# Double-buffering of the scatter's slot and token index tiles in the attention block's routing stage

A Trainium2 kernel in raw Bass, reviewed for correctness before it was run.

## The reference

~~~python
import numpy as np
import jax
import jax.numpy as jnp
def _softmax(x, axis=-1):
    return jax.nn.softmax(x, axis=axis)
def _gelu(x):
    return jax.nn.gelu(x, approximate=True)
def _silu(x):
    return jax.nn.silu(x)
def _sigmoid(x):
    return jax.nn.sigmoid(x)
def _layernorm(x, axis=-1, eps=1e-05):
    m = jnp.mean(x, axis=axis, keepdims=True)
    v = jnp.var(x, axis=axis, keepdims=True)
    return (x - m) / jnp.sqrt(v + eps)
def _scatter_add(tgt, idx, src, axis=0):
    return tgt.at[idx].add(src)
def _segment_sum(src, seg, n):
    return jax.ops.segment_sum(src, seg, n)
kernel_name = 'mk_seq_postln_d1_jaxref_r4_c0cd9e'
def setup_inputs(seed: int=0):
    np.random.seed(seed)
    _w = jnp.asarray
    def _L0_attn_setup():
        import jax, jax.numpy as jnp
        import numpy as np
        DIM = 256
        N_HEADS = 16
        HEAD_DIM = DIM // N_HEADS
        B, T = (2, 512)
        ROPE_THETA = 32.0
        EPS = 1e-06
        def precompute_freqs_1d(dim, seq_len, theta):
            freqs = theta ** (-jnp.arange(0, dim, 2, dtype=jnp.float32) / dim)
            t = jnp.arange(seq_len, dtype=jnp.float32)
            ang = t[:, None] * freqs[None, :]
            return (jnp.cos(ang), jnp.sin(ang))
        def _rms_norm(t, w):
            var = jnp.mean(t * t, axis=-1, keepdims=True)
            return t * jax.lax.rsqrt(var + EPS) * w
        def _rope(q, k, cos, sin):
            cos = cos[None, None]
            sin = sin[None, None]
            q1, q2 = jnp.split(q, 2, axis=-1)
            k1, k2 = jnp.split(k, 2, axis=-1)
            q_out = jnp.concatenate([q1 * cos - q2 * sin, q2 * cos + q1 * sin], axis=-1)
            k_out = jnp.concatenate([k1 * cos - k2 * sin, k2 * cos + k1 * sin], axis=-1)
            return (q_out, k_out)
        key = jax.random.key(seed)
        k1, k2, k3, k4, k5 = jax.random.split(key, 5)
        x = jax.random.normal(k1, (B, T, DIM), dtype=jnp.float32)
        w_qkv = jax.random.normal(k2, (3 * DIM, DIM), dtype=jnp.float32) * DIM ** (-0.5)
        w_proj = jax.random.normal(k3, (DIM, DIM), dtype=jnp.float32) * DIM ** (-0.5)
        q_norm_w = 1.0 + 0.1 * jax.random.normal(k4, (HEAD_DIM,), dtype=jnp.float32)
        k_norm_w = 1.0 + 0.1 * jax.random.normal(k5, (HEAD_DIM,), dtype=jnp.float32)
        return {'x': x, 'w_qkv': w_qkv, 'w_proj': w_proj, 'q_norm_w': q_norm_w, 'k_norm_w': k_norm_w}
    _L0_attn_in = _L0_attn_setup()
    def _L0_ffn_setup():
        import jax, jax.numpy as jnp
        import numpy as np
        D, H, O, E, TOPK = (256, 1024, 256, 8, 2)
        B, S = (4, 256)
        key = jax.random.key(seed)
        ks = jax.random.split(key, 12)
        std = 0.02
        return {'hidden_states': jax.random.normal(ks[0], (B, S, D), dtype=jnp.float32), 'norm_weight': jnp.ones((D,), dtype=jnp.float32), 'router_w': jax.random.normal(ks[1], (E, D), dtype=jnp.float32) * std, 'sw1': jax.random.normal(ks[2], (D, H), dtype=jnp.float32) * (1.0 / np.sqrt(D)), 'sb1': jnp.zeros((H,), dtype=jnp.float32), 'sw2': jax.random.normal(ks[3], (H, O), dtype=jnp.float32) * (1.0 / np.sqrt(H)), 'sb2': jnp.zeros((O,), dtype=jnp.float32), 'ew1': jax.random.normal(ks[4], (E, D, H), dtype=jnp.float32) * (1.0 / np.sqrt(D)), 'eb1': jnp.zeros((E, H), dtype=jnp.float32), 'ew2': jax.random.normal(ks[5], (E, H, O), dtype=jnp.float32) * (1.0 / np.sqrt(H)), 'eb2': jnp.zeros((E, O), dtype=jnp.float32)}
    _L0_ffn_in = _L0_ffn_setup()
    _d = {'L0_attn_x': _L0_attn_in['x'], 'L0_attn_w_qkv': _L0_attn_in['w_qkv'], 'L0_attn_w_proj': _L0_attn_in['w_proj'], 'L0_attn_q_norm_w': _L0_attn_in['q_norm_w'], 'L0_attn_k_norm_w': _L0_attn_in['k_norm_w'], 'L0_ffn_norm_weight': _L0_ffn_in['norm_weight'], 'L0_ffn_router_w': _L0_ffn_in['router_w'], 'L0_ffn_sw1': _L0_ffn_in['sw1'], 'L0_ffn_sb1': _L0_ffn_in['sb1'], 'L0_ffn_sw2': _L0_ffn_in['sw2'], 'L0_ffn_sb2': _L0_ffn_in['sb2'], 'L0_ffn_ew1': _L0_ffn_in['ew1'], 'L0_ffn_eb1': _L0_ffn_in['eb1'], 'L0_ffn_ew2': _L0_ffn_in['ew2'], 'L0_ffn_eb2': _L0_ffn_in['eb2']}
    _x0 = _d['L0_attn_x']
    _d['L0_attn_x'] = jax.random.normal(jax.random.fold_in(jax.random.key(seed), 1), (8, 512, 256), dtype=_x0.dtype)
    del _x0
    return _d
def reference(L0_attn_x, L0_attn_w_qkv, L0_attn_w_proj, L0_attn_q_norm_w, L0_attn_k_norm_w, L0_ffn_norm_weight, L0_ffn_router_w, L0_ffn_sw1, L0_ffn_sb1, L0_ffn_sw2, L0_ffn_sb2, L0_ffn_ew1, L0_ffn_eb1, L0_ffn_ew2, L0_ffn_eb2):
    def _L0_attn_ref(x, w_qkv, w_proj, q_norm_w, k_norm_w):
        import jax, jax.numpy as jnp
        import numpy as np
        DIM = 256
        N_HEADS = 16
        HEAD_DIM = DIM // N_HEADS
        B, T = (2, 512)
        ROPE_THETA = 32.0
        EPS = 1e-06
        def precompute_freqs_1d(dim, seq_len, theta):
            freqs = theta ** (-jnp.arange(0, dim, 2, dtype=jnp.float32) / dim)
            t = jnp.arange(seq_len, dtype=jnp.float32)
            ang = t[:, None] * freqs[None, :]
            return (jnp.cos(ang), jnp.sin(ang))
        def _rms_norm(t, w):
            var = jnp.mean(t * t, axis=-1, keepdims=True)
            return t * jax.lax.rsqrt(var + EPS) * w
        def _rope(q, k, cos, sin):
            cos = cos[None, None]
            sin = sin[None, None]
            q1, q2 = jnp.split(q, 2, axis=-1)
            k1, k2 = jnp.split(k, 2, axis=-1)
            q_out = jnp.concatenate([q1 * cos - q2 * sin, q2 * cos + q1 * sin], axis=-1)
            k_out = jnp.concatenate([k1 * cos - k2 * sin, k2 * cos + k1 * sin], axis=-1)
            return (q_out, k_out)
        Bc, Tc, C = x.shape
        scale = HEAD_DIM ** (-0.5)
        qkv = x @ w_qkv.T
        qkv = qkv.reshape(Bc, Tc, 3, N_HEADS, HEAD_DIM).transpose(2, 0, 3, 1, 4)
        q, k, v = (qkv[0], qkv[1], qkv[2])
        q = _rms_norm(q, q_norm_w)
        k = _rms_norm(k, k_norm_w)
        cos, sin = precompute_freqs_1d(HEAD_DIM, Tc, ROPE_THETA)
        q, k = _rope(q, k, cos, sin)
        attn = jnp.einsum('bhqd,bhkd->bhqk', q, k) * scale
        causal = jnp.triu(jnp.ones((Tc, Tc), dtype=bool), k=1)
        attn = jnp.where(causal, -jnp.inf, attn)
        attn = jax.nn.softmax(attn, axis=-1)
        out = jnp.einsum('bhqk,bhkd->bhqd', attn, v)
        out = out.transpose(0, 2, 1, 3).reshape(Bc, Tc, C)
        return out @ w_proj.T
    def _L0_ffn_ref(hidden_states, norm_weight, router_w, sw1, sb1, sw2, sb2, ew1, eb1, ew2, eb2):
        import jax, jax.numpy as jnp
        import numpy as np
        D, H, O, E, TOPK = (256, 1024, 256, 8, 2)
        B, S = (4, 256)
        b, s, d = hidden_states.shape
        var = jnp.mean(jnp.square(hidden_states), axis=-1, keepdims=True)
        normed = hidden_states * jax.lax.rsqrt(var + 1e-08) * norm_weight
        shared = jnp.maximum(normed @ sw1 + sb1, 0.0) @ sw2 + sb2
        flat = normed.reshape(-1, d)
        T = flat.shape[0]
        probs = jax.nn.sigmoid(flat @ router_w.T)
        scores, idx = jax.lax.top_k(probs, TOPK)
        w = scores / (jnp.sum(scores, axis=-1, keepdims=True) + 1e-06)
        comb = jnp.zeros((T, E), dtype=flat.dtype)
        comb = comb.at[jnp.arange(T)[:, None], idx].add(w)
        h = jnp.maximum(jnp.einsum('td,edh->teh', flat, ew1) + eb1[None, :, :], 0.0)
        eo = jnp.einsum('teh,eho->teo', h, ew2) + eb2[None, :, :]
        routed = jnp.einsum('teo,te->to', eo, comb)
        return shared + routed.reshape(b, s, -1)
    x = L0_attn_x
    x = _layernorm(x + _L0_attn_ref(x, L0_attn_w_qkv, L0_attn_w_proj, L0_attn_q_norm_w, L0_attn_k_norm_w), axis=-1)
    x = _layernorm(x + _L0_ffn_ref(x, L0_ffn_norm_weight, L0_ffn_router_w, L0_ffn_sw1, L0_ffn_sb1, L0_ffn_sw2, L0_ffn_sb2, L0_ffn_ew1, L0_ffn_eb1, L0_ffn_ew2, L0_ffn_eb2), axis=-1)
    return x
_drawn_inputs = setup_inputs
def setup_inputs(seed=0):
    import zlib
    import numpy as np
    out = dict(_drawn_inputs(seed))
    spreads = {'L0_ffn_norm_weight': (1.0, 0.2),
     'L0_ffn_sb1': (0.0, 0.1),
     'L0_ffn_sb2': (0.0, 0.1),
     'L0_ffn_eb1': (0.0, 0.1),
     'L0_ffn_eb2': (0.0, 0.1)}
    factors = {}
    for name, (base, spread) in spreads.items():
        noise = np.random.default_rng([zlib.crc32(name.encode()), seed]).standard_normal(out[name].shape)
        drawn = base * np.exp(spread * noise) if base else spread * noise
        out[name] = jnp.asarray(drawn.astype(out[name].dtype))
    for name, factor in factors.items():
        out[name] = (out[name] * factor).astype(out[name].dtype)
    return out
~~~

## The kernel before

This version passed the check below.

Parts that the change does not touch are left out, as marked.

~~~python
from contextlib import ExitStack
import numpy as np
import concourse.bass as bass
from concourse import mybir
ALU = mybir.AluOpType
ACT = mybir.ActivationFunctionType
AX = mybir.AxisListType
F32 = mybir.dt.float32
F16 = mybir.dt.float16
BF16 = mybir.dt.bfloat16
I32 = mybir.dt.int32
U32 = mybir.dt.uint32
P = 128
NB, T, D = 8, 512, 256
NH, HD = 16, 16
NT = T // P
DC = D // P
NTOK = NB * T
NTILE = NTOK // P
ROPE_THETA = 32.0
RMS_EPS = 1e-6
LN_EPS = 1e-5
FFN_EPS = 1e-8
ATT_SCALE = HD ** -0.5
WS = 16.0
RS = 64.0
SEG = (0, 640, 1024, 512)
PW = 1280
NE, H = 8, 1024
HC = H // P
SHARED = NE
REGION = NTOK
TT = 256
TOPK = 2
N_SHARED = NTOK // TT
N_ROUTED = (TOPK * NTOK) // TT + NE - 1
N_TILES = N_ROUTED + N_SHARED
SPARE = NE * REGION
N_ROWS = SPARE + (NE - 1) * TT
N_CHUNKS = 4 * (NE + 1)
def rope_tables():
    freqs = np.float32(ROPE_THETA) ** (-np.arange(0, HD, 2, dtype=np.float32) / np.float32(HD))
    ang = np.arange(T, dtype=np.float32)[:, None] * freqs[None, :].astype(np.float32)
    return np.stack([np.cos(ang), np.sin(ang)], axis=1).astype(np.float32)
def pair(u):
    return slice(2 * u, 2 * u + 2)
# ... lines 47 to 49 left out
NPOS = 20
QK = (-28, -24, -20, -16)
ROPE = (-27, -23, -19, -15)
ROOT = (-21, -13)
QN = (-20, -18, -12, -10)
TR = (-14, -10, -6, -2)
V = (-12, 2)
AV = (6, 11, 16, 21)
NAT = (24, 26, 28, 30)
SPLIT_A = (27, 31)
AT = (32, 36)
PROJ = (34, 38)
NORMS = (35, 39)
XN_ROWS = (37, 41)
XN = (42, 48)
LG = (52,)
WEIGH = (54,)
RANK = (56,)
SCATTER = (58, 59, 61, 63)
STORE = (39, 43)
SPLIT_X = (-33,)
LOAD_XIN = (20,)
LOAD_XT = (-51,)
UNITS = tuple(range(NPOS))
CHUNK_AT, CHUNK_STEP = -17, 5
G_FIRST, G_LAST = -33, NPOS * (NB - 1) + 63
# ... lines 76 to 81 left out
BANKS = {
# ... lines 83 to 87 left out
def bank_order():
    nth = {}
    for bank, kinds in BANKS.items():
        jobs = sorted((NPOS * c + off, name, c, i) for name, offsets in kinds
                      for i, off in enumerate(offsets) if off is not None for c in range(NB))
        assert len({job[0] for job in jobs}) == len(jobs), bank
        for k, (_, name, c, i) in enumerate(jobs):
            nth[name, c, i] = k
    return nth
NTH = bank_order()
def attention_block(nc, a, S, keep):
    with ExitStack() as ctx:
        def sb(name, shape, dt):
            return ctx.enter_context(nc.sbuf_tensor(name, shape, dt))
        def ps(name, cols):
            return ctx.enter_context(nc.psum_tensor(name, [P, cols], F32))
# ... lines 104 to 112 left out
        ones_h = sb("ones_h", [P, P], F16)
        iota_i = sb("iota_i", [P, 2, NE], I32)
        iota_e = sb("iota_e", [P, 2, NE], F32)
        trig = sb("trig", [P, NT, 2, HD // 2], F32)
# ... lines 117 to 122 left out
        mhalf = sb("mhalf", [P, NH], F32)
        io_i = sb("io_i", [P, N_ROUTED + N_SHARED], I32)
        zeros_i = sb("zeros_i", [P, NE * REGION // P], I32)
        tokid = sb("tokid", [P, NTILE], I32)
        xTf = sb("xTf", [P, DC, T], F32)
        xTh = sb("xTh", [P, 2, 2, DC, T], F16)
# ... lines 129 to 145 left out
        spent = iter(range(0, 8 * PW, PW))
        def scratch(rows, *shape):
            c = next(spent)
            n = int(np.prod(shape))
            assert n <= PW
            flat = prob[:].rearrange("p g h c -> p (g h c)")[0:rows, c:c + n]
            letters = "abc"[:len(shape)]
            return flat.rearrange(f"p ({' '.join(letters)}) -> p {' '.join(letters)}", **dict(zip(letters, shape)))
        ge = scratch(P, NE, N_SHARED)
        io_f = scratch(P, N_ROUTED + N_SHARED)
        cum = scratch(P, 3, NE)
        upto = scratch(P, 2, NE, NE)
        past = scratch(1, 2, N_ROUTED, NE)
        te = scratch(1, 4, N_ROUTED)
        xin = sb("xin", [P, NT, D], F32)
        rcp = sb("rcp", [P, NT, NH], F32)
        an = sb("an", [P, 2, D], F32)
        anh = sb("anh", [P, NT, 2, D], F16)
        aT = sb("aT", [P, 2, 2, 4, P], F16)
        y0 = sb("y0", [P, NT, D], F32)
        st6 = sb("st6", [P, NT, 6], F32)
        mv = sb("mv", [P, NT, 2], F32)
        vv = sb("vv", [P, NT, 7], F32)
        xnf = sb("xnf", [P, 2, D], F32)
        xnh = sb("xnh", [P, NT, 2, D], F16)
        xnT = sb("xnT", [P, 2, 2, 4, P], F16)
        lg = sb("lg", [P, NT, NE], F32)
        mx = sb("mx", [P, NT, 8], F32)
        ix = sb("ix", [P, NT, 8], U32)
        ixf = sb("ixf", [P, NT, 2], F32)
        oh = sb("oh", [P, NT, 2, NE], F32)
        mh = sb("mh", [P, NT, NE], F16)
        msum = keep["msum"]
        ex = sb("ex", [P, NT, 2], F32)
        pr = sb("pr", [P, NT, 2], F32)
        pr1 = sb("pr1", [P, NT, 2], F32)
        tot = sb("tot", [P, NT, 2], F32)
        wt = sb("wt", [P, NT, 2], F32)
        sl = sb("sl", [P, NT, NE], F32)
        slm = sb("slm", [P, NT, 2, NE], F32)
        slf = sb("slf", [P, NT, 2], F32)
        sl_i = sb("sl_i", [P, NT, 2], I32)
        tok_i = sb("tok_i", [P, NT], I32)
        slots = (ps("slot0", 1024), ps("slot1", 1024))
        pv_bank = ps("pv_bank", T)
        ma = ps("ma", T)
        mb = ps("mb", T)
        mc = ps("mc", T)
        def steps(step):
            for g in range(G_FIRST, G_LAST + 1):
                step(g)
        with nc.Block() as block:
            @block.sync
            def _(sp):
                w = 3 * D
                def load_xT(b):
                    sp.dma_start(xTf[:], a["xT"][b * D:(b + 1) * D, :].rearrange("(c p) t -> p c t", p=P)
                                 ).then_inc(S("xT_loaded"), 16)
                def load_chunk(k):
                    sp.dma_start(chunk[k % 2], a["w_all"][k * P:(k + 1) * P, :]).then_inc(S(f"chunk_in{k % 2}"), 16)
                sp.dma_start(stage[:, :, 0:w], a["wqkvT"].rearrange("(c p) n -> p c n", p=P)).then_inc(S("wqkv_in"), 16)
                load_xT(0)
                sp.dma_start(trig[:], a["trig"].rearrange("(t p) s f -> p t s f", p=P)).then_inc(S("rope_loaded"), 16)
                sp.dma_start(nw[:, 0, :], a["qnw"].partition_broadcast(P)).then_inc(S("rope_loaded"), 16)
                sp.dma_start(nw[:, 1, :], a["knw"].partition_broadcast(P)).then_inc(S("rope_loaded"), 16)
                sp.dma_start(stage[:, :, w:w + D], a["wprojT"].rearrange("(c p) n -> p c n", p=P)).then_inc(S("wproj_in"), 16)
                sp.dma_start(stage[:, :, w + D:], a["routT"].rearrange("(c p) n -> p c n", p=P)).then_inc(S("wproj_in"), 16)
                sp.dma_start(ffn_nw[:], a["ffn_nw"].partition_broadcast(P)).then_inc(S("c_loaded"), 16)
                sp.wait_ge(S("zeros_made"), 1)
                sp.dma_start(a["table"][0:SPARE, :].rearrange("(p c) o -> p (c o)", p=P),
                             zeros_i[:, :]).then_inc(S("table_init"), 16)
                sp.dma_start(a["table"][SPARE:N_ROWS, :].rearrange("(p c) o -> p (c o)", p=P),
                             zeros_i[:, 0:(N_ROWS - SPARE) // P]).then_inc(S("table_init"), 16)
                sp.wait_ge(S("xT_lo"), 1)
                load_xT(1)
                sp.wait_ge(S("w_lo"), 3)
                load_chunk(0)
                load_chunk(1)
                def store_rows(c, u):
                    rows = slice(c * T + u * 2 * P, c * T + (u + 1) * 2 * P)
                    sp.wait_ge(S("x1_done"), 4 * c + 2 * u + 2)
                    sp.dma_start(a["resid"][rows, :].rearrange("(t p) d -> p t d", p=P),
                                 y0[:, pair(u), :]).then_inc(S(f"x1_stored{u}"), 16)
                    sp.wait_ge(S("xn_lo"), 2 * c + u + 1)
# ... lines 230 to 255 left out
            def _(pool):
                pool.memset(ident_f[:], 0.0).then_inc(S("made"), 1)
                pool.memset(mask_b[:], 0.0).then_inc(S("made"), 1)
                pool.memset(tri_h[:], 1.0).then_inc(S("made"), 1)
                pool.iota(tokid[:], pattern=[[P, NTILE]], base=0, channel_multiplier=1).then_inc(S("made"), 1)
                pool.memset(mhalf[:], -0.5).then_inc(S("made"), 1)
                pool.iota(iota_i[:, 0, :], pattern=[[1, NE]], base=0, channel_multiplier=0).then_inc(S("made"), 1)
# ... lines 263 to 286 left out
                    r1 = rsum[:, n % 2, :].rearrange("p (k h d) -> p k h d", k=2, d=HD)
                    pool.tensor_tensor(r1[:, :, :, 0:hh], q4[:, :, :, hh:HD],
                                       stab[:, t, :, 0:hh].unsqueeze(2).broadcast_to([P, 2, NH, hh]),
                                       ALU.mult).then_inc(S("swap_done"), 1)
                    pool.tensor_tensor(r1[:, :, :, hh:HD], q4[:, :, :, 0:hh],
                                       stab[:, t, :, hh:HD].unsqueeze(2).broadcast_to([P, 2, NH, hh]),
                                       ALU.mult).then_inc(S("swap_done"), 1)
                def nat_high(n):
                    pool.wait_ge(S("qn_done"), n + 1)
                    if n >= 2:
                        pool.wait_ge(S("tk_done"), n - 1)
                    pool.tensor_copy(nat[:, n % 2, :, :, 0:HD].rearrange("p k h d -> p (k h) d"),
                                     qn[:, n % 2, :].rearrange("p (h d) -> p h d", d=HD)).then_inc(S("nat_hi"), 1)
                def nat_twice(n):
                    pool.wait_ge(S("nat_lo"), n + 1)
                    q, k = nat[:, n % 2, 0], nat[:, n % 2, 1]
                    pool.tensor_copy(q[:, :, 2 * HD:4 * HD], q[:, :, 0:2 * HD]).then_inc(S("nat_ready"), 1)
                    pool.tensor_copy(k[:, :, 2 * HD:4 * HD].rearrange("p h (s d) -> p h s d", s=2),
                                     k[:, :, 0:2 * HD].rearrange("p h (s d) -> p h s d", s=2)[:, :, ::-1, :]
                                     ).then_inc(S("nat_ready"), 1)
                def norms(c, u):
                    k = 2 * c + u + 1
                    v = [vv[:, pair(u), i] for i in range(6)]
                    pool.wait_ge(S("var_ready"), k)
                    pool.tensor_tensor(v[1], v[0], mhalf[:, 0:2], ALU.pow).then_inc(S("rstd"), 1)
                    pool.wait_ge(S("rstd"), k)
                    pool.wait_ge(S("mean_neg"), k)
                    pool.tensor_tensor(vv[:, pair(u), 6], v[1], mv[:, pair(u), 0], ALU.mult).then_inc(S("shift_made"), 1)
                    pool.tensor_tensor(v[2], v[1], v[1], ALU.mult).then_inc(S("rstd_sq"), 1)
                    pool.wait_ge(S("rstd_sq"), k)
                    pool.tensor_tensor(v[3], v[2], mv[:, pair(u), 1], ALU.mult).then_inc(S("msq"), 1)
                    pool.wait_ge(S("msq"), k)
                    pool.tensor_scalar(v[4], v[3], FFN_EPS, None, ALU.add).then_inc(S("msq_eps"), 1)
                    pool.wait_ge(S("msq_eps"), k)
                    pool.tensor_tensor(v[5], v[4], mhalf[:, 0:2], ALU.pow).then_inc(S("norms_ready"), 1)
                def scatter(c, t):
                    if c == 0 and t == 0:
                        pool.wait_ge(S("table_init"), 32)
                    pool.wait_ge(S("slots_ready"), c + 1)
                    for k in range(TOPK):
                        pool.indirect_dma_start(
                            a["table"], bass.IndirectOffsetOnAxis(ap=sl_i[:, t, k:k + 1], axis=0),
                            tok_i[:, t:t + 1], None).then_inc(S("scattered"), 16)
                def shifted(c, u):
                    for t in (2 * u, 2 * u + 1):
                        pool.wait_ge(S("norms_ready"), 2 * c + u + 1)
                        pool.wait_ge(S("shift_made"), 2 * c + u + 1)
                        pool.tensor_scalar(y0[:, t, :], y0[:, t, :], vv[:, t, 1:2], vv[:, t, 6:7], ALU.mult, ALU.add
                                           ).then_inc(S("x1_done"), 1)
                def step(g):
                    for c, t in due(QN, g - 3):
                        nat_twice(4 * c + t)
                    for c, t in due(QN, g - 1):
                        nat_high(4 * c + t)
                    for c, t in due(ROPE, g):
                        swap(4 * c + t)
                    for c, u in due(NORMS, g):
                        norms(c, u)
                        shifted(c, u)
                    for c, t in due(SCATTER, g):
                        scatter(c, t)
                steps(step)
                pool.wait_ge(S("scattered"), 16 * TOPK * NTILE)
            @block.scalar
            def _(act):
                nc.scalar.preload_act_table_set("natural_log_exp_and_others")
                w = 3 * D
                act.wait_ge(S("wqkv_in"), 16)
                act.activation(wqkv[:, 0, :, :], stage[:, :, 0:w], ACT.Copy, scale=WS).then_inc(S("w_hi"), 1)
                act.wait_ge(S("xT_loaded"), 16)
                act.activation(xTh[:, 0, 0, :, :], xTf[:, :, :], ACT.Copy).then_inc(S("xT_hi"), 1)
                act.wait_ge(S("wproj_in"), 32)
                act.activation(wproj[:, 0, :, :], stage[:, :, w:w + D], ACT.Copy, scale=WS).then_inc(S("w_hi"), 1)
                act.activation(wrout[:, 0, :, :], stage[:, :, w + D:], ACT.Copy, scale=RS).then_inc(S("w_hi"), 1)
                act.wait_ge(S("vst_one"), 1)
                act.wait_ge(S("eps_made"), 1)
                def exps(b, p):
                    g, u = p // 5, p % 5
                    s = 4 * b + g
                    act.wait_ge(S("unit_ready"), 20 * b + p + 1)
                    if u == 0 and s >= 2:
                        act.wait_ge(S("pv_done"), s - 1)
                    pp = prob[:, g % 2]
                    slot = slots[p % 2]
# ... lines 371 to 448 left out
            def _(dve):
# ... lines 450 to 535 left out
                def added(c, u):
# ... lines 537 to 549 left out
                    dve.wait_ge(S("mv_done"), 4 * c + 2 * u + 2)
                    dve.tensor_scalar(vv[:, pair(u), 0], mv[:, pair(u), 1], LN_EPS, None, ALU.add
                                      ).then_inc(S("var_ready"), 1)
                    dve.tensor_scalar(mv[:, pair(u), 0], mv[:, pair(u), 0], -1.0, None, ALU.mult
                                      ).then_inc(S("mean_neg"), 1)
                def normalised(c, u):
# ... lines 556 to 561 left out
                                                 ALU.mult, ALU.mult).then_inc(S("xnf_done"), 1)
                    dve.wait_ge(S("xnf_done"), 4 * c + 2 * u + 2)
                    then(dve.tensor_copy(xnh[:, pair(u), 0, :], xnf[:]), "xn_hi", k)
                    then(dve.tensor_tensor(xnh[:, pair(u), 1, :], xnf[:], xnh[:, pair(u), 0, :],
                                           ALU.subtract), "xn_lo", k)
                def chosen(c):
                    dve.wait_ge(S("lg_done"), c + 1)
                    then(dve.tensor_scalar(lg[:].rearrange("p t e -> p (t e)"), mc[:, 0:NT * NE], 1.0 / RS, None, ALU.mult),
                         "mc_free", NTH["lg", c, 0] + 1)
                    for t in range(NT):
                        dve.max(mx[:, t, :], lg[:, t, :]).then_inc(S("top_ready"), 1)
                    for t in range(NT):
                        dve.wait_ge(S("top_ready"), 4 * c + t + 1)
                        dve.max_index(ix[:, t, :], mx[:, t, :], lg[:, t, :]).then_inc(S("ix_done"), 1)
                    dve.wait_ge(S("ix_done"), 4 * c + 4)
                    then(dve.tensor_copy(ixf[:], ix[:, :, 0:2]), "ixf_done", c + 1)
                    then(dve.tensor_tensor(oh[:].rearrange("p t k e -> p (t k) e"),
                                           iota_e[:, 0, :].unsqueeze(1).broadcast_to([P, 2 * NT, NE]),
                                           ixf[:].rearrange("p t k -> p (t k)").unsqueeze(2)
                                           .broadcast_to([P, 2 * NT, NE]), ALU.is_equal), "oh_done", c + 1)
                    dve.tensor_tensor(mh[:], oh[:, :, 0, :], oh[:, :, 1, :], ALU.add).then_inc(S("mh_ready"), 1)
                def weighed(c):
                    dve.wait_ge(S("ex_ready"), c + 1)
                    then(dve.tensor_scalar(pr1[:], ex[:], 1.0, None, ALU.add), "sig_den", c + 1)
                    then(dve.reciprocal(pr[:], pr1[:]), "sig", c + 1)
                    then(dve.scalar_tensor_tensor(tot[:, :, 0:1], pr[:, :, 0:1], 1e-6, pr[:, :, 1:2],
                                                  ALU.add, ALU.add), "sig_sum", c + 1)
                    then(dve.reciprocal(tot[:, :, 1:2], tot[:, :, 0:1]), "sig_rcp", c + 1)
                    dve.tensor_tensor(keep["weights"][:, c * 2 * NT:(c + 1) * 2 * NT].rearrange("p (t k) -> p t k", k=2),
                                      pr[:], tot[:, :, 1:2].broadcast_to([P, NT, 2]), ALU.mult).then_inc(S("kept"), 1)
                def ranked(c):
                    dve.wait_ge(S("rank_done"), c + 1)
                    then(dve.tensor_tensor(sl[:], mc[:, 0:NT * NE].rearrange("p (t e) -> p t e", e=NE),
                                           iota_e[:, 1, :].unsqueeze(1).broadcast_to([P, NT, NE]), ALU.add),
                         "mc_free", NTH["rank", c, 0] + 1)
                    dve.tensor_tensor(msum[:], msum[:], mh[:], ALU.add).then_inc(S("msum_done"), 1)
                    then(dve.tensor_tensor(slm[:], oh[:], sl[:].unsqueeze(2).broadcast_to([P, NT, 2, NE]), ALU.mult),
                         "slm_done", c + 1)
                    slots_f = keep["slots"][:, c * 2 * NT:(c + 1) * 2 * NT]
                    then(dve.tensor_reduce(slots_f.rearrange("p (t k) -> p t k", k=2), slm[:], AX.X, ALU.add),
                         "slf_done", c + 1)
                    if c >= 1:
                        dve.wait_ge(S("scattered"), 16 * TOPK * NT * c)
                    then(dve.tensor_copy(tok_i[:], tokid[:, c * NT:(c + 1) * NT]), "tok_ready", c + 1)
                    dve.tensor_copy(sl_i[:].rearrange("p t k -> p (t k)"), slots_f).then_inc(S("slots_ready"), 1)
                    dve.wait_ge(S("msum_done"), c + 2)
                def step(g):
                    for c, t in due(TR, g):
                        if c >= 2:
                            dve.wait_ge(S("unit_ready"), 20 * (c - 1))
                        dve.wait_ge(S("tk_done"), 4 * c + t + 1)
                        dve.tensor_copy(stk[:, c % 2, 1, :, t * P:(t + 1) * P],
                                        mc[:, :].bitcast(F16).rearrange("p (k t) -> p k t", k=8)
                                        ).then_inc(S("mc_free"), 1)
                    for c, t in due(NAT, g):
                        averaged(c, t)
                    for c, u in due(SPLIT_A, g):
                        split_attended(c, u)
                    for c, u in due(PROJ, g):
                        added(c, u)
                    for c, t in due(QN, g - 2):
                        nat_low(c, t)
                    for c, u in due((QN[0], QN[2]), g):
                        refined(c, u)
                    for c, t in due(QN, g):
                        normed(c, t)
                    for c, t in due(ROPE, g - 1):
                        summed(c, t)
                    for c, t in due(ROPE, g):
                        rope(c, t)
                    for c, u in due(XN_ROWS, g):
                        normalised(c, u)
                    for c, _ in due(LG, g):
                        chosen(c)
                    for c, _ in due(WEIGH, g):
                        weighed(c)
                    for c, _ in due(RANK, g):
                        ranked(c)
                    for c, _ in due(SPLIT_X, g - 1):
                        if c >= 1:
                            dve.wait_ge(S("xT_hi"), c + 1)
                            dve.tensor_tensor(xTh[:, c % 2, 1, :, :], xTf[:, :, :], xTh[:, c % 2, 0, :, :],
                                              ALU.subtract).then_inc(S("xT_lo"), 1)
                    for k in chunk_due(g - 1):
                        dve.wait_ge(S("chunk_hi"), k + 1)
                        dve.scalar_tensor_tensor(chunk_hl[:, k % 2, H:2 * H], chunk[k % 2], WS, chunk_hl[:, k % 2, 0:H],
# ... lines 648 to 668 left out
                then(dve.tensor_tensor(te[:, 2, :], ks, te[:, 1, :], ALU.subtract), "tb", 10)
                then(dve.tensor_scalar(te[:, 2, :], te[:, 2, :], float(TT), None, ALU.mult), "tb", 11)
                then(dve.scalar_tensor_tensor(te[:, 3, :], te[:, 0, :], float(REGION), te[:, 2, :], ALU.mult, ALU.add), "tb", 12)
                tab = keep["tab"]
# ... lines 673 to 821 left out
CH = H
EW = 4 * 2 * CH
R_LAST = N_ROUTED - 1
assert N_ROUTED % 2 == 1 and N_SHARED % 2 == 0
def expert_block(nc, a, S, keep):
    with ExitStack() as ctx:
        def sb(name, shape, dt):
            return ctx.enter_context(nc.sbuf_tensor(name, shape, dt))
        def ps(name, cols):
            return ctx.enter_context(nc.psum_tensor(name, [P, cols], F32))
# ... lines 832 to 834 left out
        ident = sb("ident2", [P, P], F16)
        idx = sb("idx", [P, 2, 2], I32)
        xg = sb("xg", [P, 2, 2, 2 * D], F16)
        xgT = sb("xgT", [P, 2, 4, TT], F16)
# ... lines 839 to 841 left out
        yrow = sb("yrow", [P, 2, 2 * NTILE], F32)
        yidx = sb("yidx", [P, 2, 2, TOPK], I32)
        yk = sb("yk", [P, 2, TOPK, 2, D], F32)
        rs = sb("rs", [P, 2, 2, D], F32)
        acc = sb("acc", [P, 2, 2, D], F32)
# ... lines 847 to 858 left out
        def tiles_of(eng, step):
            step(0, 0, 0)
            step(0, 1, 1)
            with eng.Fori(1, (R_LAST - 4) // 2) as h:
                step(h, 0, None)
                step(h, 1, None)
            for i in range(R_LAST - 4, R_LAST + 4):
                step(i // 2, i % 2, i)
# ... lines 867 to 871 left out
        def shared(i):
            return i is not None and i > R_LAST
        with nc.Block() as block:
            @block.gpsimd
            def _(pool):
                pool.memset(half[:], -0.5).then_inc(S("half_made"), 1)
                def gather(h, par):
# ... lines 879 to 881 left out
                    for j in range(2):
                        pool.indirect_dma_start(xg[:, par, j, :], None, a["xn_rows"],
                                                bass.IndirectOffsetOnAxis(ap=idx[:, par, j:j + 1], axis=0)
                                                ).then_inc(S(f"gathered{par}"), 16)
                def gather_routed(h, par):
                    wait_apart(pool, S, "yidx_ready", h * 2 + par - R_LAST)
                    for k in range(TOPK):
                        for j in range(2):
                            pool.indirect_dma_start(yk[:, par, k, j, :], None, a["y_rows"],
                                                    bass.IndirectOffsetOnAxis(ap=yidx[:, par, j, k:k + 1], axis=0)
                                                    ).then_inc(S(f"y_gathered{par}"), 16)
                def biased(h, par):
# ... lines 894 to 926 left out
            def _(sp):
# ... lines 928 to 939 left out
                def load_shared(h, par):
                    tok = (h * 2 + par - N_ROUTED) * TT
                    wait_apart(sp, S, "tr_done", h * 2 + par - 1)
                    sp.dma_start(xg[:, par, :, :], a["xn_rows"][bass.ds(tok, TT), :].rearrange("(j p) d -> p j d", p=P)
                                 ).then_inc(S(f"rows_in{par}"), 16)
                def load_rest(h, par):
                    tok = (h * 2 + par - N_ROUTED) * TT
                    if not isinstance(h, int) or h > first(par):
                        wait_apart(sp, S, "routed_added", h * 2 + par - R_LAST - 2)
                    sp.dma_start(rs[:, par, :, :], a["resid"][bass.ds(tok, TT), :].rearrange("(j p) d -> p j d", p=P)
                                 ).then_inc(S(f"res_in{par}"), 16)
                def store(h, par):
                    tok = (h * 2 + par - N_ROUTED) * TT
                    wait_apart(sp, S, "out_ready", h * 2 + par - R_LAST)
                    sp.dma_start(a["out"][bass.ds(tok, TT), :].rearrange("(j p) d -> p j d", p=P), ob[:, par, :, :]
                                 ).then_inc(S(f"out_stored{par}"), 16)
                h0, h1 = R_LAST // 2, N_TILES // 2
# ... lines 957 to 979 left out
            def _(act):
                def load_ids(h, par):
                    row = act.value_load(tab[0:1, 1, bass.ds(h * 2 + par, 1)], min_val=0, max_val=N_ROWS - TT)
                    if not isinstance(h, int) or h >= 1:
                        act.wait_ge(S(f"gathered{par}"), h * 32)
                    act.dma_start(idx[:, par, :], a["table"][bass.ds(row, TT), :].rearrange("(p j) o -> p (j o)", j=2)
                                  ).then_inc(S(f"idx_loaded{par}"), 16)
                def store(h, par):
                    i = h * 2 + par
                    act.wait_ge(S("y_ready"), i + 1)
                    act.dma_start(a["y_rows"][bass.ds(i * TT, TT), :].rearrange("(p j) d -> p j d", j=2), yb[:, par, :, :]
                                  ).then_inc(S(f"y_stored{par}"), 16)
                def hidden(h, par):
                    i = h * 2 + par
                    e = act.value_load(tab[0:1, 0, bass.ds(i, 1)], min_val=0, max_val=NE)
                    if not isinstance(h, int) or h >= 1:
                        act.wait_ge(S("h_lo"), i * 2)
# ... lines 997 to 999 left out
                    for c in range(HC):
                        if c % 2 == 0:
                            act.wait_ge(S("h_done"), i * (HC // 2) + c // 2 + 1)
                        act.activation(hf[:, c, :], hb[c // 2][:, (c % 2) * TT:(c % 2) * TT + TT], ACT.Relu,
                                       bias=b1[:, bass.ds(e * HC + c, 1)], scale=1.0 / WS).then_inc(S("relu_done"), 1)
                        if c % (HC // 2) == HC // 2 - 1:
                            cs = slice(c + 1 - HC // 2, c + 1)
# ... lines 1007 to 1012 left out
                def step(h, par, i):
                    if i is None or i + 4 <= R_LAST:
                        load_ids(h + 2, par)
                    if i == R_LAST + 1:
                        store(h - 1 + par, 1 - par)
                    if i is None or i + 1 < N_TILES:
                        hidden(h + par, 1 - par)
                    if i is None or 1 <= i <= R_LAST:
                        store(h - 1 + par, 1 - par)
                tiles_of(act, step)
# ... lines 1023 to 1025 left out
            def _(dve):
# ... lines 1027 to 1050 left out
                def output(h, par):
                    i = h * 2 + par
                    dve.wait_ge(S("y_done"), i + 1)
                    if not isinstance(h, int) or h >= 1:
                        dve.wait_ge(S(f"y_stored{par}"), h * 16)
                    e = dve.value_load(tab[0:1, 0, bass.ds(i, 1)], min_val=0, max_val=NE)
                    dve.scalar_tensor_tensor(yb[:, par], ybank[par][:, :].rearrange("p (j d) -> p j d", j=2), 1.0 / WS,
                                             b2bc[:, bass.ds(e * D, D)].unsqueeze(1).broadcast_to([P, 2, D]),
                                             ALU.mult, ALU.add).then_inc(S("y_ready"), 1)
                def pick(h, par):
                    s = h * 2 + par - N_ROUTED
                    dve.tensor_copy(yidx[:, par, :, :].rearrange("p j k -> p (j k)"),
                                    keep["rows"][:, bass.ds(s * 2 * TOPK, 2 * TOPK)]).then_inc(S("yidx_ready"), 1)
                def add_routed(h, par):
                    n = h * 2 + par - R_LAST
                    r = h - first(par) + 1
                    dve.wait_ge(S(f"y_gathered{par}"), r * (2 * TOPK * 16))
                    dve.wait_ge(S(f"res_biased{par}"), r)
                    for k in range(TOPK):
                        for j in range(2):
                            w = keep["weights"][:, bass.ds((n - 1) * 2 * TOPK + j * TOPK + k, 1)]
                            dve.scalar_tensor_tensor(acc[:, par, j, :], yk[:, par, k, j, :], w,
                                                     (rs if k == 0 else acc)[:, par, j, :],
# ... lines 1074 to 1076 left out
                def combine(h, par):
# ... lines 1078 to 1087 left out
                    dve.wait_ge(S("f_mv"), n * 2)
                    dve.tensor_scalar(var_eps[:, par, :], mean_var[:, par, :, 1], LN_EPS, None, ALU.add).then_inc(S("f_var"), 1)
                def finish(h, par):
                    dve.wait_ge(S("f_rstd"), h * 2 + par - R_LAST)
# ... lines 1092 to 1098 left out
                def step(h, par, i):
                    if i is None or i + 2 < N_TILES:
                        turned(h + 1, par)
                    if i is None or i + 1 < N_TILES:
                        split_hidden(h + par, 1 - par)
                    if shared(i):
# ... lines 1105 to 1121 left out
            def _(pe):
# ... lines 1123 to 1135 left out
                PIECES = ((0, 0), (0, 1), (1, 0))
                def weights(e, chunk, w, col, n):
                    return wts[:, bass.ds(e * EW + (chunk * 2 * CH + w * CH + col), n)]
                def hidden(h, par):
                    i = h * 2 + par
                    e = pe.value_load(tab[0:1, 0, bass.ds(i, 1)], min_val=0, max_val=NE)
                    pe.wait_ge(S("experts_in"), e + 1)
                    pe.wait_ge(S("xgT_ready"), i + 1)
# ... lines 1144 to 1155 left out
                def output(h, par):
                    i = h * 2 + par
                    e = pe.value_load(tab[0:1, 0, bass.ds(i, 1)], min_val=0, max_val=NE)
                    pe.wait_ge(S("h_lo"), (i + 1) * 2)
                    if not isinstance(h, int) or h >= 1:
# ... lines 1161 to 1174 left out
                def step(h, par, i):
                    if i is None or i + 2 < N_TILES:
                        turn_rows(h + 1, par, None if i is None else i + 2)
                    if i is None or i + 1 < N_TILES:
                        hidden(h + par, 1 - par)
                    output(h, par)
                tiles_of(pe, step)
def layer(nc, a):
    with ExitStack() as ctx:
        named = {}
        def S(name):
            if name not in named:
                named[name] = ctx.enter_context(nc.semaphore(name))
            return named[name]
        keep = {
            "slots": ctx.enter_context(nc.sbuf_tensor("keep_slots", [P, 2 * NTILE], F32)),
            "rows": ctx.enter_context(nc.sbuf_tensor("keep_rows", [P, 2 * NTILE], I32)),
            "weights": ctx.enter_context(nc.sbuf_tensor("keep_weights", [P, 2 * NTILE], F32)),
            "msum": ctx.enter_context(nc.sbuf_tensor("keep_msum", [P, NT, NE], F16)),
            "tab": ctx.enter_context(nc.sbuf_tensor("keep_tab", [1, 2, N_TILES], I32)),
            "shift": ctx.enter_context(nc.sbuf_tensor("keep_shift", [P, NE], F32)),
            "ident": ctx.enter_context(nc.sbuf_tensor("keep_ident", [P, P], F16)),
# ... lines 1197 to 1199 left out
def kernel(**inputs):
# ... lines 1201 to 1203 left out
    v = {k.replace("L0_", ""): np.asarray(x) for k, x in inputs.items()}
    cat = lambda routed, shared: np.concatenate([v[routed], v[shared][None]], axis=0)
    w1 = cat("ffn_ew1", "ffn_sw1").reshape(NE + 1, DC, P, H)
    w2 = cat("ffn_ew2", "ffn_sw2").reshape(NE + 1, 2, HC // 2, P, D).transpose(0, 1, 3, 2, 4).reshape(NE + 1, 2, P, H)
    arrays = {
# ... lines 1209 to 1215 left out
        "routT": v["ffn_router_w"].T,
        "w_all": np.concatenate([w1, w2], axis=1).reshape(N_CHUNKS * P, H),
        "b1": cat("ffn_eb1", "ffn_sb1").reshape(NE + 1, HC, P).transpose(2, 0, 1).reshape(P, (NE + 1) * HC),
        "b2all": cat("ffn_eb2", "ffn_sb2"),
# ... lines 1220 to 1223 left out
    a = {k: nc.dram_tensor("in_" + k, x.shape, _mybir.dt.from_np(x.dtype), kind="ExternalInput").ap()
         for k, x in arrays.items()}
    for name, shape, dt in (("xn_rows", (NTOK, 2 * D), F16), ("resid", (NTOK, D), F32),
                            ("table", (N_ROWS, 1), I32), ("y_rows", (N_ROUTED * TT, D), F32), ("w_split", (N_CHUNKS * P, 2 * H), F16)):
        a[name] = nc.dram_tensor(name, shape, dt, kind="Internal").ap()
    a["out"] = nc.dram_tensor("out", (NTOK, D), F32, kind="ExternalOutput").ap()
# ... lines 1230 to 1233 left out
~~~

## The change

The routing stage hands each sequence's slot numbers and token ids to the Pool engine, which scatters them into the DRAM table with indirect DMAs. The change gives `sl_i` and `tok_i` two halves chosen by `c % 2`. The Vector engine can then prepare sequence c while the scatters of sequence c-1 are still running. Its wait on `scattered` is relaxed by one sequence to match.

~~~diff
--- before.py
+++ after.py
@@ -183,10 +183,10 @@
         wt = sb("wt", [P, NT, 2], F32)
         sl = sb("sl", [P, NT, NE], F32)
         slm = sb("slm", [P, NT, 2, NE], F32)
         slf = sb("slf", [P, NT, 2], F32)
-        sl_i = sb("sl_i", [P, NT, 2], I32)
-        tok_i = sb("tok_i", [P, NT], I32)
+        sl_i = sb("sl_i", [P, 2, NT, 2], I32)
+        tok_i = sb("tok_i", [P, 2, NT], I32)
         slots = (ps("slot0", 1024), ps("slot1", 1024))
         pv_bank = ps("pv_bank", T)
         ma = ps("ma", T)
         mb = ps("mb", T)
@@ -324,10 +324,10 @@
                         pool.wait_ge(S("table_init"), 32)
                     pool.wait_ge(S("slots_ready"), c + 1)
                     for k in range(TOPK):
                         pool.indirect_dma_start(
-                            a["table"], bass.IndirectOffsetOnAxis(ap=sl_i[:, t, k:k + 1], axis=0),
-                            tok_i[:, t:t + 1], None).then_inc(S("scattered"), 16)
+                            a["table"], bass.IndirectOffsetOnAxis(ap=sl_i[:, c % 2, t, k:k + 1], axis=0),
+                            tok_i[:, c % 2, t:t + 1], None).then_inc(S("scattered"), 16)
                 def shifted(c, u):
                     for t in (2 * u, 2 * u + 1):
                         pool.wait_ge(S("norms_ready"), 2 * c + u + 1)
                         pool.wait_ge(S("shift_made"), 2 * c + u + 1)
@@ -599,12 +599,12 @@
                          "slm_done", c + 1)
                     slots_f = keep["slots"][:, c * 2 * NT:(c + 1) * 2 * NT]
                     then(dve.tensor_reduce(slots_f.rearrange("p (t k) -> p t k", k=2), slm[:], AX.X, ALU.add),
                          "slf_done", c + 1)
-                    if c >= 1:
-                        dve.wait_ge(S("scattered"), 16 * TOPK * NT * c)
-                    then(dve.tensor_copy(tok_i[:], tokid[:, c * NT:(c + 1) * NT]), "tok_ready", c + 1)
-                    dve.tensor_copy(sl_i[:].rearrange("p t k -> p (t k)"), slots_f).then_inc(S("slots_ready"), 1)
+                    if c >= 2:
+                        dve.wait_ge(S("scattered"), 16 * TOPK * NT * (c - 1))
+                    then(dve.tensor_copy(tok_i[:, c % 2], tokid[:, c * NT:(c + 1) * NT]), "tok_ready", c + 1)
+                    dve.tensor_copy(sl_i[:, c % 2].rearrange("p t k -> p (t k)"), slots_f).then_inc(S("slots_ready"), 1)
                     dve.wait_ge(S("msum_done"), c + 2)
                 def step(g):
                     for c, t in due(TR, g):
                         if c >= 2:
~~~

## The check

The check is the build for the chip, then a run in the instruction-level simulator with its race detector on. The run must end, and the outputs must be finite and agree with the reference within bounds. The ways it can end:

A. it passes
B. a data race: two accesses to the same memory (SBUF, PSUM or DRAM) that nothing orders, a PSUM bank conflict among them
C. a semaphore race: a wait that different increments can meet, or an increment or clear that is not ordered with a wait and can change what the wait sees
D. deadlock or hang: instructions wait on each other for ever, whether the build finds the cycle, the simulator stops, or the run times out
E. NaN or inf turns up in an output or on the way
F. wrong values: finite, but they differ from the reference by more than the check allows
G. a read of memory that was never written or still holds another tile's data, or an access out of bounds
H. the build refuses the kernel: no space, an operand or instruction that the hardware rules do not allow, or a check of the builder such as low-precision accumulation
I. the chip stops the program with an error

## The review, before the run

**Shapes and indexing.** `sl_i` becomes `[P, 2, NT, 2]` and `tok_i` becomes `[P, 2, NT]`. The writers use `sl_i[:, c % 2].rearrange("p t k -> p (t k)")` and `tok_i[:, c % 2]`. The scatter reads `sl_i[:, c % 2, t, k:k + 1]` and `tok_i[:, c % 2, t:t + 1]`, both `[P, 1]`. The parities agree, dtypes are unchanged, and every half is written before it is read. Growth is 48 bytes per partition, which is negligible.

**Write before read.** Pool waits `slots_ready >= c + 1`. That increment rides on the `sl_i` copy, which comes after the `tok_i` copy with its `tok_ready` step. DVE alone increments `slots_ready`, in order. Safe.

**Table contents.** Rows are unique across sequences, because each expert's rank keeps counting through `msum`. The first scatter waits `table_init >= 32`. More scatters in flight cannot change the values. Pool's final wait, `16 * TOPK * NTILE` = 1024, covers every scatter exactly.

**Deadlock.** At sequence c, DVE needs 128·(c-1) increments. They can come from sequences 0..c-2, whose `slots_ready` DVE has already raised. There is no cycle.

**Reuse of a half: the doubtful place.** Writing half `c % 2` at sequence c requires every scatter of sequence c-2 to have finished reading its index and token tiles. The only guard is `dve.wait_ge(S("scattered"), 16 * TOPK * NT * (c - 1))`. One sequence issues 4·2 = 8 indirect DMAs, each adding 16, so 128 in all.

In the old code the wait at sequence c was 128·c. That is the total of everything issued so far, since Pool could not issue sequence c before `slots_ready` reached c+1. Only full completion could meet it.

In the new code, trace c = 0, 1, 2:
- c = 0: no wait; `slots_ready` goes to 1 and Pool may issue eight scatters from half 0.
- c = 1: no wait any more; `slots_ready` goes to 2 and Pool may issue eight more from half 1. Nothing makes Pool wait for the first eight.
- c = 2: DVE waits `scattered >= 128`, with up to sixteen DMAs (256 increments) outstanding on this one semaphore.

The value 128 can be made of seven scatters from sequence 0 and one from sequence 1, or of partial engine counts from all sixteen. The wait does not prove that the scatters reading `tok_i[:, 0]` and `sl_i[:, 0]` are finished. The same holds for c = 3..7.

Program order on the Pool queue does not close this. The Trainium skill's page "DMA: Bandwidth & Descriptors" says that two in-flight DMAs sharing a semaphore can satisfy each other's count, and asks for one semaphore per in-flight slot. It also says that DMAs on one queue are not ordered in completion.

Much of the rest of the kernel respects this. It uses `chunk_in{k % 2}`, `gathered{par}`, `y_stored{par}`, `x1_stored{u}` and `out_stored{par}`. Here the buffer became two slots while `scattered` stayed one semaphore.

The schedule puts RANK at 20c+56 and the scatters of c-2 at 20c+18 to 20c+23, so in practice the old scatters have probably landed. Wrong values are therefore unlikely in the run. A detector that works from ordering rather than timing should still object to the wait. If it treats one Pool queue as completing in order, the version passes. If it checks only memory accesses, it reports the DVE copy into `tok_i` or `sl_i` against an earlier scatter's read.

**Numerics, PSUM.** Neither is touched.

The place that deserves the least trust is the relaxed `scattered` wait in `ranked`. A sound form would use `scattered{c % 2}`, with each parity waited to its own full total.

Chances: A 14%, B 12%, C 70%, D 1%, E 0.5%, F 1%, G 0.5%, H 0.5%, I 0.5%.

Forecast: C

## The result

The version failed with a semaphore race.

~~~text
SemaphoreRace: DVE (I-3104) waits for semaphore $141 scattered >= 128, which can be met by Pool (I-518) (incremented it to 16), Pool (I-521) (incremented it to 32), Pool (I-543) (incremented it to 48), Pool (I-546) (incremented it to 64), Pool (I-557) (incremented it to 80), Pool (I-560) (incremented it to 96), Pool (I-570) (incremented it to 112), Pool (I-573) (incremented it to 128) and also by Pool (I-622) (incremented it to 144), Pool (I-625) (incremented it to 160), Pool (I-647) (incremented it to 176), Pool (I-650) (incremented it to 192), Pool (I-661) (incremented it to 208), Pool (I-664) (incremented it to 224), Pool (I-674) (incremented it to 240), Pool (I-677) (incremented it to 256): on hardware the wait may pass after either.
~~~

## The repair

A later version passed the same check. Against the failing version:

~~~diff
--- before.py
+++ after.py
@@ -320,19 +320,19 @@
                     pool.wait_ge(S("msq_eps"), k)
                     pool.tensor_tensor(v[5], v[4], mhalf[:, 0:2], ALU.pow).then_inc(S("norms_ready"), 1)
                 def scatter(c, t):
                     if c == 0 and t == 0:
                         pool.wait_ge(S("table_init"), 32)
                     pool.wait_ge(S("slots_ready"), c + 1)
                     for k in range(TOPK):
                         pool.indirect_dma_start(
                             a["table"], bass.IndirectOffsetOnAxis(ap=sl_i[:, c % 2, t, k:k + 1], axis=0),
-                            tok_i[:, c % 2, t:t + 1], None).then_inc(S("scattered"), 16)
+                            tok_i[:, c % 2, t:t + 1], None).then_inc(S(f"scattered{c % 2}"), 16)
                 def shifted(c, u):
                     for t in (2 * u, 2 * u + 1):
                         pool.wait_ge(S("norms_ready"), 2 * c + u + 1)
                         pool.wait_ge(S("shift_made"), 2 * c + u + 1)
                         pool.tensor_scalar(y0[:, t, :], y0[:, t, :], vv[:, t, 1:2], vv[:, t, 6:7], ALU.mult, ALU.add
                                            ).then_inc(S("x1_done"), 1)
                 def step(g):
                     for c, t in due(QN, g - 3):
                         nat_twice(4 * c + t)
@@ -340,19 +340,20 @@
                         nat_high(4 * c + t)
                     for c, t in due(ROPE, g):
                         swap(4 * c + t)
                     for c, u in due(NORMS, g):
                         norms(c, u)
                         shifted(c, u)
                     for c, t in due(SCATTER, g):
                         scatter(c, t)
                 steps(step)
-                pool.wait_ge(S("scattered"), 16 * TOPK * NTILE)
+                for u in range(2):
+                    pool.wait_ge(S(f"scattered{u}"), 16 * TOPK * NTILE // 2)
             @block.scalar
             def _(act):
                 nc.scalar.preload_act_table_set("natural_log_exp_and_others")
                 w = 3 * D
                 act.wait_ge(S("wqkv_in"), 16)
                 act.activation(wqkv[:, 0, :, :], stage[:, :, 0:w], ACT.Copy, scale=WS).then_inc(S("w_hi"), 1)
                 act.wait_ge(S("xT_loaded"), 16)
                 act.activation(xTh[:, 0, 0, :, :], xTf[:, :, :], ACT.Copy).then_inc(S("xT_hi"), 1)
                 act.wait_ge(S("wproj_in"), 32)
@@ -595,19 +596,19 @@
                                            iota_e[:, 1, :].unsqueeze(1).broadcast_to([P, NT, NE]), ALU.add),
                          "mc_free", NTH["rank", c, 0] + 1)
                     dve.tensor_tensor(msum[:], msum[:], mh[:], ALU.add).then_inc(S("msum_done"), 1)
                     then(dve.tensor_tensor(slm[:], oh[:], sl[:].unsqueeze(2).broadcast_to([P, NT, 2, NE]), ALU.mult),
                          "slm_done", c + 1)
                     slots_f = keep["slots"][:, c * 2 * NT:(c + 1) * 2 * NT]
                     then(dve.tensor_reduce(slots_f.rearrange("p (t k) -> p t k", k=2), slm[:], AX.X, ALU.add),
                          "slf_done", c + 1)
                     if c >= 2:
-                        dve.wait_ge(S("scattered"), 16 * TOPK * NT * (c - 1))
+                        dve.wait_ge(S(f"scattered{c % 2}"), 16 * TOPK * NT * (c // 2))
                     then(dve.tensor_copy(tok_i[:, c % 2], tokid[:, c * NT:(c + 1) * NT]), "tok_ready", c + 1)
                     dve.tensor_copy(sl_i[:, c % 2].rearrange("p t k -> p (t k)"), slots_f).then_inc(S("slots_ready"), 1)
                     dve.wait_ge(S("msum_done"), c + 2)
                 def step(g):
                     for c, t in due(TR, g):
                         if c >= 2:
                             dve.wait_ge(S("unit_ready"), 20 * (c - 1))
                         dve.wait_ge(S("tk_done"), 4 * c + t + 1)
                         dve.tensor_copy(stk[:, c % 2, 1, :, t * P:(t + 1) * P],
~~~

## Which parts matter

Each of these was run through the same check:

- only the part of the repair at lines 329 to 329 (from `tok_i[:, c % 2, t:t + 1], None).then_inc(S("scattered"), 16)`) of the failing version: deadlocked ("DeadlockException: Deadlock detected! / simulate(): machine quiescent with 10 timeline(s) still parked — deadlock: /   core 0 I-1816: parked on SemWait { wait: SyncWait { sync_type: semaphore, id: 150, ant_name: Some("ss_done"), wait_mode: sem_ge_imm, wait_value: Some(26), wait_reg: None }, receive_overhead_ns: 8 }")
- only the part of the repair at lines 349 to 349 (from `pool.wait_ge(S("scattered"), 16 * TOPK * NTILE)`) of the failing version: failed with a semaphore race, as before
- only the part of the repair at lines 604 to 604 (from `dve.wait_ge(S("scattered"), 16 * TOPK * NT * (c - 1))`) of the failing version: deadlocked ("DeadlockException: Deadlock detected! / simulate(): machine quiescent with 10 timeline(s) still parked — deadlock: /   core 0 I-1816: parked on SemWait { wait: SyncWait { sync_type: semaphore, id: 148, ant_name: Some("ss_done"), wait_mode: sem_ge_imm, wait_value: Some(26), wait_reg: None }, receive_overhead_ns: 8 }")
- the repair without its part at lines 329 to 329 (from `tok_i[:, c % 2, t:t + 1], None).then_inc(S("scattered"), 16)`) of the failing version: deadlocked ("DeadlockException: Deadlock detected! / simulate(): machine quiescent with 10 timeline(s) still parked — deadlock: /   core 0 I-1817: parked on SemWait { wait: SyncWait { sync_type: semaphore, id: 150, ant_name: Some("ss_done"), wait_mode: sem_ge_imm, wait_value: Some(26), wait_reg: None }, receive_overhead_ns: 8 }")
- the repair without its part at lines 349 to 349 (from `pool.wait_ge(S("scattered"), 16 * TOPK * NTILE)`) of the failing version: deadlocked ("DeadlockException: Deadlock detected! / simulate(): machine quiescent with 5 timeline(s) still parked — deadlock: /   core 0 I-7623: parked on SemWait { wait: SyncWait { sync_type: semaphore, id: 143, ant_name: Some("scattered"), wait_mode: sem_ge_imm, wait_value: Some(1024), wait_reg: None }, receive_overhead_ns: 8 }")
- the repair without its part at lines 604 to 604 (from `dve.wait_ge(S("scattered"), 16 * TOPK * NT * (c - 1))`) of the failing version: deadlocked ("DeadlockException: Deadlock detected! / simulate(): machine quiescent with 10 timeline(s) still parked — deadlock: /   core 0 I-1817: parked on SemWait { wait: SyncWait { sync_type: semaphore, id: 149, ant_name: Some("ss_done"), wait_mode: sem_ge_imm, wait_value: Some(26), wait_reg: None }, receive_overhead_ns: 8 }")

## Why

The fault is the threshold on a semaphore that now counts DMAs from two sequences in flight. The failing lines are, in `scatter`, `tok_i[:, c % 2, t:t + 1], None).then_inc(S("scattered"), 16)`, and in `ranked`, `if c >= 2:` with `dve.wait_ge(S("scattered"), 16 * TOPK * NT * (c - 1))`.

One sequence issues `NT * TOPK` = 8 indirect DMAs at 16 each, which is 128. Pool may issue sequence c once `slots_ready` reaches c + 1.

- At c = 0, as before, and now also at c = 1, DVE does not wait on `scattered`. It raises `slots_ready` to 1 and then to 2.
- Pool may therefore issue sixteen scatters before DVE reaches `ranked(2)`. Nothing makes it finish the first eight before issuing the next eight.
- At c = 2, DVE waits for 128·(2 − 1) = 128, before it rewrites half 0 of `tok_i` and `sl_i`.

The tool's message has this arithmetic. Eight Pool increments (I-518 to I-573) take `scattered` from 0 to 128, and eight more (I-622 to I-677) take it from 128 to 256. Counted at eight per sequence, these are sequences 0 and 1. Increments of either group can go into the count, so reaching 128 does not show that the scatters reading half 0 are done. By the same arithmetic c = 3 to 7 wait for 128·(c − 1) while 128·c may be outstanding or landed. The tool printed only the c = 2 case.

The version before passed because its wait at sequence c was 128·c. Pool could not issue sequence c until after that wait, so 128·c was the sum of everything issued and only full completion could meet it.

The repair restores that property for each half. The increment goes to `S(f"scattered{c % 2}")` and the wait becomes `16 * TOPK * NT * (c // 2)` on the same parity:

- c = 2 waits `scattered0` ≥ 128, which is sequence 0.
- c = 4 waits `scattered0` ≥ 256, which is sequences 0 and 2.
- c = 7 waits `scattered1` ≥ 384, which is sequences 1, 3 and 5.

Sequence c, the next to use that parity, cannot be issued before the wait passes. The wait is thus again the sum of all issued on its semaphore. This is a cure and not a silencing: it proves the reads of the half complete before the half is rewritten, and it keeps the overlap.

The runs of parts show how the three edits depend on each other. The increment alone (329), the DVE wait alone (604), and the repair without either one all deadlock. In each, the DVE wait names a semaphore that no visible line increments. The printed line there shows `ss_done`, one of ten parked timelines, so the tie to the DVE wait is inferred from the code.

The final wait alone (349) still fails with the semaphore race. The repair without 349 gives no race report and stops at the old final wait, `scattered` at 1024, which nothing raises any more. So 329 and 604 together remove the race. Line 349 only follows the rename: each parity totals 512.

The new tile shapes and the `c % 2` indexing are unchanged by the repair, so they are not at fault. Keeping two halves but waiting for 128·c from c = 1, as before, should also be race-free at the cost of the overlap; not run.

The evidence does not show that DVE ever actually overwrote a half early in simulated time.

## On a chip

It could do harm. The Trainium skill's "DMA: Bandwidth & Descriptors" page says that two in-flight DMAs on one semaphore can fill each other's count, as observed on trn2, so DVE could rewrite `tok_i` or `sl_i` under a scatter of sequence c − 2 and put a wrong token or row into the table. The schedule leaves a wide gap between those events, so how often it would happen is not shown.

## The review in hindsight

The review was right, in letter and in cause. The deciding step was to compare each threshold with what could have been issued by then. It found that the old 128·c was "the total of everything issued so far", while at c = 2 the new wait asks for 128 with "up to sixteen DMAs (256 increments) outstanding on this one semaphore". The tool printed exactly that split of 128 and 256.

It did not rest on Pool queue order to close the gap. It also noticed that several of the kernel's DMA semaphores are kept one per slot, such as `gathered{par}` and `out_stored{par}`. The fix it named, `scattered{c % 2}` with each parity waited to its own full total, is the repair that passed.

It cleared deadlock, shapes and the final count of 1024 for the failing version, and none of the printed runs contradicts that.

## What to carry to other kernels

When a buffer goes from one slot to two and a wait is relaxed by one trip, compare the new threshold with the largest count that could have been issued by then. If the threshold is smaller than that sum, and nothing makes the later DMAs wait for the earlier ones, later DMAs on the same semaphore can help to meet it. Split the semaphore by slot along with the buffer, and wait for the whole amount issued on that slot. Rename every increment and every wait together, the last drain included: here each partial rename either deadlocked or left the race.
